# A change to a kernel

A Trainium2 kernel in raw Bass. Each change is traced through the code before it is run; then its result is given, and at the end why.

## The inputs

From the reference program:

~~~python
kernel_name = 'mk_xattn_ffn_d1_seqx_r8_1ece05'
~~~

The reference program's inputs, by name, type and shape:

~~~text
x: float32 [16, 256, 128]
ctx_768: float32 [16, 64, 96]
L0_xattn_Wq: float32 [128, 128]
L0_xattn_bq: float32 [128]
L0_xattn_Wk: float32 [96, 128]
L0_xattn_bk: float32 [128]
L0_xattn_Wv: float32 [96, 128]
L0_xattn_bv: float32 [128]
L0_xattn_Wo: float32 [128, 128]
L0_xattn_bo: float32 [128]
L0_ffn_gate_w: float32 [64, 128]
L0_ffn_gate_bias: float32 [64]
L0_ffn_eg_w: float32 [64, 64, 128]
L0_ffn_eu_w: float32 [64, 64, 128]
L0_ffn_ed_w: float32 [64, 128, 64]
L0_ffn_sg_w: float32 [128, 128]
L0_ffn_su_w: float32 [128, 128]
L0_ffn_sd_w: float32 [128, 128]
~~~

## The kernel

This version passes the check below. Parts that the changes do not touch are left out, as marked.

~~~python
from contextlib import ExitStack
import numpy as np
import concourse.bass as bass
from concourse import mybir
F32 = mybir.dt.float32
BF16 = mybir.dt.bfloat16
I32 = mybir.dt.int32
U32 = mybir.dt.uint32
ALU = mybir.AluOpType
ACT = mybir.ActivationFunctionType
AX = mybir.AxisListType
P = 128
B = 16
TPB = 2
TOK = TPB * P
KV = 64
D = 128
DC = 96
NH = 16
DH = D // NH
HP = NH // 2
VW = 32
PARTS = 3
BIAS_STEPS = 1 + PARTS ** 2
RG = 4
HR = NH // RG
CHUNK = 2 * TOK
E = 64
INTER = 64
G = 8
TOPK = 6
QUAD = 4
SLOTS = 4
YS_SLOTS = 4
U = P // 2
MOST_OPENED = TOK // U
HALVES = P // U
PAGES = (2 * E + B * TOK * TOPK // U) // HALVES
SPLIT = B - 3
SPLIT_UNITS = E + SPLIT * TOK * TOPK // U
NQ = PAGES // QUAD
OLD_PAGES = SPLIT_UNITS // HALVES
NEW_PAGES = PAGES - OLD_PAGES
HELD = E // (HALVES * QUAD)
SPLIT_QUAD = SPLIT_UNITS // HALVES // QUAD
UNIT_TILES = (SPLIT_UNITS - E + P - 1) // P
CODES = HALVES * P // (HALVES * QUAD)
FILL = B * TOK * TOPK // P // B
OLD_FILLS = 1 + OLD_PAGES // FILL
FILLS = OLD_FILLS + 1 + NEW_PAGES // FILL
FIRST_SUM = (E // HALVES + FILL) // QUAD + 4
STORE_BEHIND = SLOTS + 2
FIRST_STORE = FIRST_SUM + 2 * TPB + STORE_BEHIND
GATHERS_A_QUAD = TOPK // 2
FIRST_BEAT = FIRST_SUM - 6
LANDED_AT = FIRST_SUM - 3
MOST_A_QUAD = 4
AT_ONCE = 4
SHARED_FIRST = 2
CODES_AT = 2
SHARED_AT = FIRST_SUM - 3
SCALE = 1.0 / float(np.sqrt(DH))
EPS = 1e-5
BIG = 3.0e38
TAKEN = -1.0e38
ROUTE_STEPS = 18
PLACE_STEPS = 19
VBUFS = 3
X_PIECES = ((0, 1), (1, 2), (2, 4), (4, 8), (8, 12), (12, 16))
CTX_PIECES = ((0, 1), (1, 2), (2, 6), (6, 16))
UPFRONT = 5
MADE = 9
XN2_SLOTS = 6
A_BATCH = TPB * TOPK
SENT_A_TURN = 10
HELD_BACK = 5
def build(nc, x, ctx_cols, wq, bq, wk, bk, wv, bv, wo, bo, gate_cols, gate_bias, expert_gu, expert_d, shared_gu, shared_d, out, old_pages, new_pages, old_results, new_results):
    with ExitStack() as ctx:
        def sb(name, shape, dt=F32):
            return ctx.enter_context(nc.sbuf_tensor(name, shape, dt))
        def ps(name, cols):
            return ctx.enter_context(nc.psum_tensor(name, [P, cols], F32))
        def sem(name):
            return ctx.enter_context(nc.semaphore(name))
        bank_s = ps("bank_s", RG * CHUNK)
        bank_q = ps("bank_q", 512)
        bank_o = ps("bank_o", 512)
        bank_r = ps("bank_r", 512)
        bank_w = ps("bank_w", 512)
        chunk = [bank_s[:, c * CHUNK:(c + 1) * CHUNK] for c in range(RG)]
        xt_ps = [bank_s[:, i * 512:(i + 1) * 512] for i in range(2)]
        gu_ps = [bank_s[:, i * 512:(i + 1) * 512] for i in range(2, 4)]
        w_gu = sb("w_gu", [P, E, 2 * INTER])
        w_d = sb("w_d", [HALVES * INTER, E, D])
        sgu_t = sb("sgu_t", [D, 2 * P])
        sg_t, su_t = sgu_t[:, 0:P], sgu_t[:, P:2 * P]
        sd_t = sb("sd_t", [P, D])
        x_all = sb("x_all", [P, B * TOK])
        xb = sb("xb", [P, B * TPB, D])
        ident = sb("ident", [P, P])
        before = sb("before", [P, P])
        before_h = sb("before_h", [P, P], BF16)
        ones_h = sb("ones_h", [P, P], BF16)
        head_mask = sb("head_mask", [P, NH])
        mask_r = sb("mask_r", [P, HR])
        below = sb("below", [P, HR])
        half_mask = sb("half_mask", [P, 2])
        iota_e = sb("iota_e", [P, E])
        zeros = sb("zeros", [P, E])
        wq_s = sb("wq_s", [D, D])
        wk_s = sb("wk_s", [DC, D])
        wv_s = sb("wv_s", [DC, D])
        wo_s = sb("wo_s", [D, D])
        bq_s = sb("bq_s", [D, 1])
        bqs_s = sb("bqs_s", [D, 1])
        bk_s = sb("bk_s", [D, 1])
        bv_s = sb("bv_s", [D, 1])
        bv_rep = sb("bv_rep", [D, P])
        bo_s = sb("bo_s", [P, D])
        bias_s = sb("bias_s", [P, TPB * D])
        bias_rest = sb("bias_rest", [P, TPB * D])
        bias_h = sb("bias_h", [P, TPB * D], BF16)
        row_h = sb("row_h", [P, P], BF16)
        gw_t = sb("gw_t", [D, E])
        gb_s = sb("gb_s", [P, E])
        gb_half = sb("gb_half", [P, E])
        bkm_s = sb("bkm_s", [P, HR])
        minus_half = sb("minus_half", [P, 2 * TPB])
        empty = sb("empty", [P, FILL, D])
        st1 = sb("st1", [P, TPB, 6])
        mv = sb("mv", [P, 2 * TPB, 2])
        mv1, mv2 = mv[:, 0:TPB, :], mv[:, TPB:, :]
        ve = sb("ve", [P, 2 * TPB])
        nmr = [sb(f"nmr{i}", [P, 2 * TPB]) for i in range(2)]
        rstd = [sb(f"rstd{i}", [P, 2 * TPB]) for i in range(2)]
        st2 = sb("st2", [P, TPB, 6])
        xn = sb("xn", [P, TPB, D])
        xn_t = sb("xn_t", [P, TOK])
        q_t = [sb(f"q_t{i}", [P, TOK]) for i in range(2)]
        k_exp = [sb(f"k_exp{i}", [P, HR * KV]) for i in range(2)]
        v_s = [sb(f"v_s{i}", [P, HP, VW]) for i in range(VBUFS)]
        minus_max = sb("minus_max", [P, TPB, P])
        q_less = [sb(f"q_less{u}", [P, TOK]) for u in range(2)]
        p_t = sb("p_t", [P, RG, CHUNK])
        o_raw = sb("o_raw", [P, 2, TOK])
        rsum = sb("rsum", [P, TPB * NH])
        o_s = sb("o_s", [P, TPB * NH, DH])
        o_t = sb("o_t", [P, TOK])
        xn2 = [sb(f"xn2_{i}", [P, TPB, D]) for i in range(XN2_SLOTS)]
        sig = sb("sig", [P, TPB, E])
        score = sb("score", [P, TPB, E])
        grp = sb("grp", [P, TPB, G + 4])
        grp_top = sb("grp_top", [P, TPB, 8])
        grp_rep = sb("grp_rep", [P, TPB, G + 4])
        msk = sb("msk", [P, TPB, E + 2])
        msk_rep = sb("msk_rep", [P, TPB, E + 2])
        top = sb("top", [P, TPB, 8])
        top_at = sb("top_at", [P, TPB, 8], U32)
# ... lines 159 to 183 left out
        unit = sb("unit", [P, UNIT_TILES])
        at_or_under = sb("at_or_under", [P, SPLIT, E], BF16)
        opened_by = sb("opened_by", [P, UNIT_TILES + 1])
        batches_by = sb("batches_by", [P, UNIT_TILES + 1])
# ... lines 188 to 241 left out
        def line(ap):
            return ap.rearrange("(a n) -> a n", a=1)
        def col(ap):
            return ap.rearrange("(p a) -> p a", a=1)
        def pages_before(b):
            return (E if b < SPLIT else 2 * E) // HALVES + FILL * (b + 1)
        def quads_before(b):
            return pages_before(b) // QUAD
        def fills_before(b):
            if b < SPLIT:
                return 1 + (pages_before(b) - OLD_PAGES % FILL + FILL - 1) // FILL
            return OLD_FILLS + 1 + (pages_before(b) - OLD_PAGES - NEW_PAGES % FILL + FILL - 1) // FILL
        def quad_in(both, q):
            new = q >= SPLIT_QUAD
            at = q - SPLIT_QUAD if new else q
            return both[new][at:at + 1, :, :, :]
        def held(q):
            for start in (0, SPLIT_QUAD):
                if start <= q < start + HELD:
                    return HALVES * QUAD * (q - start)
            return None
        def read_before(q):
            return sum(held(i) is None for i in range(q))
        def code_of(q, half):
            n = q - HELD if q < SPLIT_QUAD else UNIT_TILES * (CODES // HALVES) + q - SPLIT_QUAD - HELD
            return codes[0:1, HALVES * n + half:HALVES * n + half + 1]
        def shared_of(q):
            b, odd = divmod(q - SHARED_AT, 2)
            b += SHARED_FIRST
            return (b, odd) if SHARED_FIRST <= b < B else (None, None)
        def on(n):
            return 0 <= n < B
        def norms(b):
            return slice(0 if on(b + 3) else TPB, 2 * TPB if on(b - 2) else TPB)
        def any_norm(b):
            return on(b + 3) or on(b - 2)
        FIRST_BODY, BODIES_END = -3, B + 3
        def filling(b):
            return 1 <= b <= 2
        block = ctx.enter_context(nc.Block())
        @block.sync
        def _(sp):
            def load_x(i):
                part = slice(TPB * X_PIECES[i][0], TPB * X_PIECES[i][1])
                sp.dma_start(xb[:, part, :], x_v[:, part, :]).then_inc(x_in[i], 16)
            def load_ctx(i):
                part = slice(CTX_PIECES[i][0], CTX_PIECES[i][1])
                sp.dma_start(ctx_t[:, part, :], ctx_cols[:, part, :]).then_inc(ctx_in[i], 16)
            def load_experts(w):
                part = slice(4 * w, 4 * w + 4)
                sp.dma_start(w_gu[:, part, :], expert_gu[:, part, :]).then_inc(experts_in, 16)
                sp.dma_start(w_d[0:INTER, part, :], expert_d[:, part, :]).then_inc(experts_in, 16)
                last = w == B - 1
                sp.dma_start(w_d[INTER:2 * INTER, 4 * w:4 * w + 4 - last, :], expert_d[:, 4 * w + 1:4 * w + 5 - last, :]).then_inc(experts_in, 16)
                if last:
                    sp.dma_start(w_d[INTER:2 * INTER, E - 1:E, :], expert_d[:, 0:1, :]).then_inc(experts_in, 16)
# ... lines 298 to 331 left out
            def pages_complete(batches):
                for i in range(XN2_SLOTS):
                    sp.wait_ge(scattered[i], 16 * A_BATCH * ((batches - i + XN2_SLOTS - 1) // XN2_SLOTS))
            def store_results(q):
                j = q % SLOTS
                sp.wait_ge(y_ready, q + 1)
                sp.dma_start(quad_in(results_v, q).rearrange("a p g h -> (a p) g h"), y_s[j][:, :, :]).then_inc(y_out[j], 16)
            def store(b):
                sp.wait_ge(summed, TPB * (b + 1))
                sp.dma_start(out_v[:, b * TPB:(b + 1) * TPB, :], xb[:, b * TPB:(b + 1) * TPB, :]).then_inc(out_done, 16)
            stored = 0
            for q in range(NQ):
                j = q % SLOTS
                if q == 0:
                    pages_complete(SPLIT)
                if q == SPLIT_QUAD:
                    pages_complete(B)
                if q >= SLOTS:
                    sp.wait_ge(pxt_done, q - SLOTS + 1)
                sp.dma_start(pg[j][:, :, :], quad_in(pages_v, q).rearrange("a p g h -> (a p) g h")).then_inc(page_in[j], 16)
                if q >= STORE_BEHIND:
                    store_results(q - STORE_BEHIND)
                if q == FIRST_STORE + 2 * TPB * stored:
                    store(stored)
                    stored += 1
            for q in range(NQ - STORE_BEHIND, NQ):
                store_results(q)
            for b in range(stored, B):
                store(b)
            sp.wait_ge(out_done, 16 * B)
        @block.gpsimd
        def _(pool):
            pool.memset(ident[:, :], 0.0).then_inc(zeroed, 1)
            pool.memset(head_mask[:, :], 1.0).then_inc(zeroed, 1)
            pool.wait_ge(zeroed, 2)
            pool.affine_select(out=ident[:, :], in_=ident[:, :], compare_op=ALU.not_equal, fill=1.0, base=0,
                               pattern=[[-1, P]], channel_multiplier=1).then_inc(ident_made, 1)
            pool.affine_select(out=head_mask[:, :], in_=head_mask[:, :], compare_op=ALU.is_ge, fill=0.0, base=0,
                               pattern=[[-DH, NH]], channel_multiplier=1).then_inc(halved, 1)
            pool.wait_ge(halved, 1)
            pool.affine_select(out=head_mask[:, :], in_=head_mask[:, :], compare_op=ALU.is_ge, fill=0.0, base=DH - 1,
                               pattern=[[DH, NH]], channel_multiplier=-1).then_inc(made, 1)
            pool.memset(before[:, :], 1.0).then_inc(zeroed, 1)
            pool.memset(zeros[:, :], 0.0).then_inc(made, 1)
            pool.memset(minus_half[:, :], -0.5).then_inc(made, 1)
            pool.memset(grp[:, :, G:], BIG).then_inc(made, 1)
            pool.memset(msk[:, :, E:], BIG).then_inc(made, 1)
            pool.wait_ge(zeroed, 3)
            pool.affine_select(out=before[:, :], in_=before[:, :], compare_op=ALU.is_ge, fill=0.0, base=-1,
                               pattern=[[1, P]], channel_multiplier=-1).then_inc(made, 1)
            pool.iota(iota_e[:, :], [[1, E]], base=0, channel_multiplier=0,
                      allow_small_or_imprecise_dtypes=True).then_inc(made, 1)
            pool.iota(base2[:, :], [[U, E]], base=U, channel_multiplier=0,
                      allow_small_or_imprecise_dtypes=True).then_inc(made, 1)
            pool.iota(unit[:, :], [[P, UNIT_TILES]], base=E, channel_multiplier=1,
                      allow_small_or_imprecise_dtypes=True).then_inc(made, 1)
            for i in range(VBUFS):
                pool.memset(v_s[i][:, :, :], 0.0).then_inc(values_zeroed, 1)
            def inverse_deviations(b):
                part = norms(b)
                pool.wait_ge(ve_done, b + 4)
                if b >= FIRST_BODY + 2:
                    if on(b + 3):
                        pool.wait_ge(xn_ready, TPB * (b + 2))
                    if b >= 4:
                        pool.wait_ge(xn2_ready, TPB * (b - 3))
                pool.tensor_tensor(rstd[b % 2][:, part], ve[:, part], minus_half[:, part], ALU.pow).then_inc(rstd_done, 1)
            def scatter(n, t, k):
                if t == 0 and k == 0:
                    pool.wait_ge(place_ready, n + 1)
                    pool.wait_ge(xn2_ready, TPB * (n + 1))
                    pool.wait_ge(prefilled, 16 * fills_before(n))
                pool.indirect_dma_start(out=(new_pages if n >= SPLIT else old_pages)[:, :], out_offset=bass.IndirectOffsetOnAxis(
                    ap=place_i[:, TPB * n + t, k:k + 1], axis=0), in_=xn2[n % XN2_SLOTS][:, t, :],
                    in_offset=None).then_inc(scattered[n % XN2_SLOTS], 16)
            def sent_by(b):
                return max(0, SENT_A_TURN * (b - 2) - HELD_BACK)
            def scatters(first, after):
                for i in range(first, after):
                    n, place = divmod(i, A_BATCH)
                    scatter(n, place // TOPK, place % TOPK)
            def beat(q, part):
                if q >= NQ:
                    return
                if part == 0:
                    pool.wait_ge(act_ready, q + 1)
                elif part == 1:
                    pool.wait_ge(pxt_ready, min(q + 2, NQ))
                elif part == 2:
                    pool.wait_ge(h_ready, HALVES * (q + 1))
                else:
                    pool.wait_ge(y_ready, q)
            def turn_beat(b, i):
                if i == 0 and on(b + 2):
                    pool.wait_ge(xts_ready, b + 3)
                elif i == 1 and on(b - 1):
                    pool.wait_ge(raw_ready, b)
                elif i == 2 and on(b - 2):
                    pool.wait_ge(xn2_ready, TPB * (b - 2) + 1)
                elif i == 3 and on(b - 2):
                    pool.wait_ge(x2t_ready, b - 1)
                elif i in (4, 5) and on(b):
                    pool.wait_ge(p_ready, RG * b + 2 * i - 7)
                elif i == 6 and on(b - 2):
                    pool.wait_ge(sig_ready, b - 1)
                elif i == 7 and on(b + 2):
                    pool.wait_ge(kexp_ready, HR * (b + 2) + 2)
                elif i == 8 and on(b - 1):
                    pool.wait_ge(ot_ready, b)
                elif i == 9 and on(b + 2):
                    pool.wait_ge(vblk_ready, 2 * (b + 3))
            for b in range(FIRST_BODY - 1, BODIES_END):
                for i in range(sent_by(b - 1), sent_by(b)):
                    turn_beat(b, i - sent_by(b) + SENT_A_TURN)
                    scatters(i, i + 1)
                if any_norm(b + 1):
                    inverse_deviations(b + 1)
            scatters(sent_by(BODIES_END - 1), SPLIT * A_BATCH + AT_ONCE)
            for i in range(SPLIT * A_BATCH + AT_ONCE, B * A_BATCH):
                beat(*divmod(i - SPLIT * A_BATCH - AT_ONCE, MOST_A_QUAD))
                scatters(i, i + 1)
            def gather_beat(step):
                late, late_part = divmod(step, MOST_A_QUAD)
                q, part = divmod(step, GATHERS_A_QUAD)
                if LANDED_AT + late > FIRST_BEAT + q:
                    beat(LANDED_AT + late, late_part)
                else:
                    beat(FIRST_BEAT + q, (0, 2, 3)[part])
            def gather(n):
                landed = quads_before(n // TPB)
                done = (new_results[0:(landed - SPLIT_QUAD) * QUAD * P, :] if n // TPB >= SPLIT
                        else old_results[0:landed * QUAD * P, :])
                if n % TPB == 0:
                    for j in range(SLOTS):
                        pool.wait_ge(y_out[j], 16 * ((landed - j + SLOTS - 1) // SLOTS))
                if n >= YS_SLOTS:
                    pool.wait_ge(summed, n - YS_SLOTS + 1)
                for k in range(TOPK):
                    gather_beat(TOPK * n + k)
                    pool.indirect_dma_start(out=ys[n % YS_SLOTS][:, k, :], out_offset=None, in_=done,
                                            in_offset=bass.IndirectOffsetOnAxis(ap=place_i[:, n, k:k + 1], axis=0)
                                            ).then_inc(ys_in[n % YS_SLOTS], 16)
            for n in range(TPB * B):
                gather(n)
        @block.scalar
        def _(act):
            for dst, src in ((wq_s, wq), (wk_s, wk)):
                act.dma_start(dst[:, :], src).then_inc(proj_in, 16)
            for dst, src in ((bq_s, bq), (bk_s, bk)):
                act.dma_start(dst[:, :], col(src)).then_inc(qk_bias_in, 16)
            act.dma_start(wo_s[:, :], wo).then_inc(out_in, 16)
            act.dma_start(bv_s[:, :], col(bv)).then_inc(out_in, 16)
            act.dma_start(bo_s[:, :], line(bo).to_broadcast([P, D])).then_inc(out_in, 16)
            act.dma_start(gb_s[:, :], line(gate_bias).to_broadcast([P, E])).then_inc(gate_in, 16)
            def copy(dst, src):
                return act.activation(dst, src, ACT.Copy)
            def transposed_x(n):
                act.wait_ge(xt_done, n + 1)
                copy(xn_t[:, :], bank_q[:, 0:TOK]).then_inc(xts_ready, 1)
            def evacuate_qk(n):
                act.wait_ge(qkv_done, n + 1)
                act.activation(q_t[n % 2][:, :], bank_q[:, 0:TOK], ACT.Identity, bias=bqs_s[:, 0:1], scale=SCALE).then_inc(q_ready, 1)
                for i in range(HR):
                    act.activation(k_exp[n % 2][:, i * KV:(i + 1) * KV], bank_q[:, TOK:TOK + KV], ACT.Identity,
                                   bias=bkm_s[:, i:i + 1], scale=mask_r[:, i:i + 1]).then_inc(kexp_ready, 1)
            def transposed_x2(n):
                act.wait_ge(x2t_done, n + 1)
                copy(x_all[:, n * TOK:(n + 1) * TOK], bank_r[:, 0:TOK]).then_inc(x2t_ready, 1)
            def exps(b):
                if b > 0:
                    act.wait_ge(pv_done, b)
                for c in range(RG):
                    act.wait_ge(chunk_done, RG * b + c + 1)
                    act.activation(p_t[:, c, :], chunk[c], ACT.Exp).then_inc(p_ready, 1)
            def copy_raw(b):
                act.wait_ge(pv_done, b + 1)
                copy(o_raw[:, :, :].rearrange("p s q -> p (s q)"), bank_o[:, :]).then_inc(raw_ready, 1)
            def transposed_o(b):
                act.wait_ge(ot_done, b + 1)
                copy(o_t[:, :], bank_o[:, 0:TOK]).then_inc(ot_ready, 1)
            def half_tanh(n):
                act.wait_ge(logit_done, n + 1)
                act.activation(sig[:, :, :].rearrange("p t e -> p (t e)"), bank_r[:, TOK:TOK + TPB * E], ACT.Tanh,
                               scale=0.5).then_inc(sig_ready, 1)
            def evacuate_v(n):
                if n >= VBUFS:
                    act.wait_ge(pv_done, n - VBUFS + 1)
                for h in range(2):
                    rows = slice(h * KV, (h + 1) * KV)
                    copy(v_s[n % VBUFS][rows, :, h * (DH + 1):h * (DH + 1) + DH],
                         bank_q[rows, TOK + KV:TOK + KV + D].rearrange("p (a h d) -> p a h d", h=2, d=DH)[
                             :, :, h, :]).then_inc(vblk_ready, 1)
            def normalise(n, tile, dst, side, at, done):
                act.wait_ge(nmr_done, at + 4)
                for t in range(TPB):
                    c = tile + t
                    act.activation(dst[:, t, :], xb[:, TPB * n + t, :], ACT.Identity, bias=nmr[side][:, c:c + 1],
                                   scale=rstd[side][:, c:c + 1]).then_inc(done, 1)
            def normalise_x(n, side):
                normalise(n, 0, xn, side, n - 3, xn_ready)
            def normalise_x2(n, side):
                if n >= XN2_SLOTS:
                    act.wait_ge(scattered[n % XN2_SLOTS], 16 * A_BATCH * (n // XN2_SLOTS))
                normalise(n, TPB, xn2[n % XN2_SLOTS], side, n + 2, xn2_ready)
            def copy_ranks(n):
                act.wait_ge(ranks_done, n + 1)
                act.wait_ge(placed, PLACE_STEPS * n)
                copy(ranks[:, :, :].rearrange("p a e -> p (a e)"), bank_r[:, 0:(TPB + 1) * E]).then_inc(ranks_ready, 1)
            def body(b):
                side = b % 2
                if filling(b):
                    if on(b - 3):
                        copy_ranks(b - 3)
                    if on(b - 2):
                        normalise_x2(b - 2, side)
                    transposed_x(b + 2)
                    if on(b - 2):
                        transposed_x2(b - 2)
                    copy_raw(b - 1)
                    if on(b - 2):
                        half_tanh(b - 2)
                    transposed_o(b - 1)
                    exps(b)
                    evacuate_qk(b + 2)
                else:
                    if on(b + 2):
                        transposed_x(b + 2)
                    if on(b - 1):
                        copy_raw(b - 1)
                    if on(b - 3):
                        copy_ranks(b - 3)
                    if on(b - 2):
                        normalise_x2(b - 2, side)
                    if on(b - 2):
                        transposed_x2(b - 2)
                    if on(b):
                        exps(b)
                    if on(b - 2):
                        half_tanh(b - 2)
                    if on(b + 2):
                        evacuate_qk(b + 2)
                    if on(b - 1):
                        transposed_o(b - 1)
                if on(b + 2):
                    evacuate_v(b + 2)
                if on(b + 3):
                    normalise_x(b + 3, side)
            body(FIRST_BODY)
            act.wait_ge(dve_made, 2)
            act.wait_ge(values_zeroed, VBUFS)
            body(FIRST_BODY + 1)
            for b in range(FIRST_BODY + 2, BODIES_END):
                body(b)
            def page_x(q):
                act.wait_ge(pxt_done, q + 1)
                copy(pxt[q % 2][:, :], xt_ps[q % 2]).then_inc(pxt_ready, 1)
            def page_result(q):
                j = q % SLOTS
                act.wait_ge(y_done, q + 1)
                if q >= SLOTS:
                    act.wait_ge(y_out[j], 16 * (q // SLOTS))
                copy(y_s[j][:, :, :], y_ps[q % 2][:, :].rearrange("p (g h) -> p g h", g=QUAD)).then_inc(y_ready, 1)
            upper_experts = {}
            def fetch_gu_upper(q):
                act.wait_ge(codes_ready, 1)
                v = nc.values_load(code_of(q, 1), engines=(mybir.EngineType.Activation,), min_val=0,
                                   max_val=E ** QUAD - 1,
                                   skip_runtime_bounds_check_because="it packs four results of max_index over E experts")
                upper_experts[q] = [(v // E ** g) % E for g in range(QUAD)]
                if q >= 2:
                    act.wait_ge(gu_done, q - 1)
                for g, e in enumerate(upper_experts[q]):
                    copied = copy(gu_now[q % 2][:, g, 1, :], w_gu[:, bass.ds(e, 1), :].rearrange("p e i -> p (e i)"))
                copied.then_inc(gu_upper, 1)
            def fetch_d_upper(q):
                if q >= 3:
                    act.wait_ge(y_done, q - 2)
                for g, e in enumerate(upper_experts.pop(q)):
                    copied = copy(d_now[q % 3][INTER:2 * INTER, g, :],
                                  w_d[INTER:2 * INTER, bass.ds((e + (E - 1)) % E, 1), :].rearrange("p e h -> p (e h)"))
                copied.then_inc(d_upper, 1)
            def quad(q):
                act.wait_ge(gu_done, q + 1)
                if q > 0:
                    act.wait_ge(h_ready, HALVES * q)
                act.activation(s_act[:, :, :, :].rearrange("p g h t -> p (g h t)"), gu_ps[q % 2][0:INTER, :], ACT.Silu).then_inc(act_ready, 1)
                if q + 1 < NQ:
                    page_x(q + 1)
                b, odd = shared_of(q)
                if b is not None and not odd:
                    shared(b)
                if q > 0:
                    page_result(q - 1)
                if q + 2 < NQ and held(q + 2) is None:
                    fetch_gu_upper(q + 2)
                    fetch_d_upper(q + 2)
            def shared(b):
                act.wait_ge(sh_in, b + 1)
                if b >= 2:
                    act.wait_ge(sh_ready, b - 1)
                act.activation(sh_act[b % 2][:, :], sh_bank[b % 2][:, 0:TOK], ACT.Silu).then_inc(sh_silu, 1)
            act.wait_ge(experts_in, 48 * B + 16)
            page_x(0)
            for b in range(SHARED_FIRST):
                shared(b)
            for q in range(NQ):
                quad(q)
            page_result(NQ - 1)
        @block.vector
        def _(dve):
            dve.memset(empty[:, :, :], 0.0).then_inc(empty_ready, 1)
            dve.wait_ge(made, MADE)
            dve.memset(fill[:, :], 0.0)
            dve.memset(ones_h[:, :], 1.0)
            dve.memset(ones_e[:, :], 1.0)
            dve.memset(first_page[:, :], float(E))
            dve.tensor_copy(iota_h[:, :], iota_e[:, :])
            digit_at = ident[:, :].rearrange("p (q g h) -> p q g h", g=QUAD, h=HALVES)
            for g in range(QUAD):
                if g == 0:
                    dve.tensor_copy(digits[:, :, :], digit_at[:, :, 0, :]).then_inc(digits_made, 1)
                else:
                    dve.wait_ge(digits_made, g)
                    dve.scalar_tensor_tensor(out=digits[:, :, :], in0=digit_at[:, :, g, :], scalar=float(E ** g), in1=digits[:, :, :],
                                             op0=ALU.mult, op1=ALU.add).then_inc(digits_made, 1)
            for j in range(2):
                dve.memset(h_t[j][:, :, :, :], 0.0).then_inc(h_zeroed, 1)
            dve.memset(minus_max[:, :, :], 0.0)
            for r in range(RG):
                rows = slice(r * VW, (r + 1) * VW)
                dve.tensor_copy(below[rows, :].rearrange("p (u v) -> p u v", u=2),
                                ident[rows, r * VW:(r + 1) * VW].rearrange("p (u s) -> p u s", u=2)[:, :, 0:2])
            for u in range(2):
                dve.tensor_reduce(mask_r[:, 2 * u:2 * u + 2], head_mask[:, :].rearrange("p (r u v) -> p u v r", r=RG, u=2)[:, 1 - u, :, :],
                                  AX.X, ALU.add).then_inc(masks_made, 1)
            dve.wait_ge(masks_made, 2)
            for u in range(2):
                dve.tensor_tensor(half_mask[:, u:u + 1], mask_r[:, 2 - 2 * u:3 - 2 * u], mask_r[:, 3 - 2 * u:4 - 2 * u], ALU.add)
            for r in range(PARTS):
                rows = slice(r * VW, (r + 1) * VW)
                made_rows = dve.tensor_copy(row_h[rows, :], ident[rows, r * VW:r * VW + 1].to_broadcast([VW, P]))
            made_rows.then_inc(dve_made, 1)
            def x_tile(i):
                return xb[:, bass.ds(i, 1), :].rearrange("p t h -> p (t h)")
            def stats(n, t, st, st_done):
                dve.bn_stats(st[:, t, :], x_tile(TPB * n + t)).then_inc(st_done, 1)
            def aggregate(st, mv, mv_done):
                for t in range(TPB):
                    dve.bn_aggr(mv[:, t, :], st[:, t, :]).then_inc(mv_done, 1)
            def maxima(b, j):
                dve.tensor_reduce(minus_max[:, j, :].rearrange("p (r u s) -> p r u s", r=RG, u=2)[:, :, :, 0:2],
                                  bank_s[:, :].rearrange("p (r t u v k) -> p r t u v k", r=RG, t=TPB, u=2, k=KV)[:, :, j, :, :, :], AX.X,
                                  ALU.max, negate=True).then_inc(mx_done, 1)
            def routing(n, fillers):
                at = {}
                def chained(name, ins):
                    at[name] = len(at) + 1
                    ins.then_inc(route, 1)
                def after(name):
                    dve.wait_ge(route, n * ROUTE_STEPS + at[name])
                def filler():
                    if fillers:
                        fillers.pop(0)()
                dve.wait_ge(sig_ready, n + 1)
                chained("score", dve.scalar_tensor_tensor(out=score[:, :, :], in0=sig[:, :, :], scalar=0.5,
                                                          in1=gb_half[:, :].unsqueeze(1).to_broadcast([P, TPB, E]),
                                                          op0=ALU.mult, op1=ALU.add))
                after("score")
                chained("groups", dve.tensor_reduce(grp[:, :, 0:G], score[:, :, :].rearrange("p t (g e) -> p t g e", g=G),
                                                    AX.X, ALU.max))
                after("groups")
                filler()
                for t in range(TPB):
                    chained(("top_groups", t), dve.max(grp_top[:, t, :], grp[:, t, :]))
                filler()
                after(("top_groups", 1))
                filler()
                for t in range(TPB):
                    chained(("kept", t), dve.match_replace(grp_rep[:, t, :], grp_top[:, t, :], grp[:, t, :], -BIG))
                for t in range(TPB):
                    after(("kept", t))
                    chained(("masked", t), dve.scalar_tensor_tensor(
                        out=msk[:, t, 0:E].rearrange("p (g e) -> p g e", g=G),
                        in0=grp_rep[:, t, 0:G].unsqueeze(2).to_broadcast([P, G, E // G]), scalar=TAKEN,
                        in1=score[:, t, :].rearrange("p (g e) -> p g e", g=G), op0=ALU.is_lt, op1=ALU.mult))
                filler()
                after(("masked", 1))
                filler()
                for t in range(TPB):
                    chained(("top", t), dve.max(top[:, t, :], msk[:, t, :]))
                after(("top", 1))
                chained("sum", dve.tensor_reduce(wsum[:, :], top[:, :, 8 - TOPK:8], AX.X, ALU.add))
                for t in range(TPB):
                    chained(("chosen", t), dve.match_replace(msk_rep[:, t, :], top[:, t, :], msk[:, t, :], -BIG))
                    chained(("index", t), dve.max_index(top_at[:, t, :], top[:, t, :], msk[:, t, :]))
                after("sum")
                chained("divisor", dve.tensor_scalar(wsum[:, :], wsum[:, :], 1e-8, None, ALU.add))
                after(("chosen", 1))
                dve.tensor_scalar(chosen[:, :, :], msk_rep[:, :, 0:E], TAKEN, None, ALU.is_lt).then_inc(chosen_ready, 1)
                after("divisor")
                chained("factor", dve.reciprocal(wsum[:, :], wsum[:, :]))
                after("factor")
                chained("weight", dve.tensor_tensor(weight[:, TPB * n:TPB * (n + 1), :], top[:, :, 8 - TOPK:8],
                                                    wsum[:, :].unsqueeze(2).to_broadcast([P, TPB, TOPK]), ALU.mult))
                assert len(at) == ROUTE_STEPS
            places_at = {}
            def place_step(n, name, ins):
                places_at.setdefault(name, len(places_at) + 1)
                ins.then_inc(placed, 1)
            def after_place_step(n, name):
                dve.wait_ge(placed, PLACE_STEPS * n + places_at[name])
            nothing = lambda: None
            def find_rows(n, midway):
# ... lines 745 to 748 left out
                if n > 0:
                    dve.wait_ge(placed, PLACE_STEPS * n)
                if n == SPLIT:
                    dve.memset(fill[:, :], 0.0).then_inc(fresh, 1)
                    dve.tensor_scalar(base2[:, :], iota_e[:, :], 1.0, float(U), ALU.add, ALU.mult).then_inc(fresh, 1)
# ... lines 754 to 764 left out
                for m in range(2, MOST_OPENED + 1):
# ... lines 766 to 768 left out
                    after(("opens", m))
                last_page = first_page[:, :] if n in (0, SPLIT) else next_page[:, n - 1, E - 1:E]
                chained("pages", dve.tensor_tensor_scan(next_page[:, n, :], opens[:, :], zeros[:, :], last_page, ALU.add, ALU.add))
                chained("fill", dve.scalar_tensor_tensor(out=fill[:, :], in0=opens[:, :], scalar=-float(U),
# ... lines 773 to 783 left out
                chained("on", dve.scalar_tensor_tensor(out=base2[:, :], in0=opens[:, :], scalar=float(U), in1=base2[:, :],
                                                       op0=ALU.mult, op1=ALU.add))
# ... lines 786 to 793 left out
            def pick_rows(n):
                after_place_step(n, "row")
                if n > 0:
                    dve.wait_ge(place_ready, n)
                place_step(n, "pick", dve.tensor_tensor(picked[:, :, :, :], is_expert[:, :, :, :],
                                                        row[:, :, :].unsqueeze(2).to_broadcast([P, TPB, TOPK, E]), ALU.mult))
                assert len(places_at) == PLACE_STEPS
            def places_to_int(n):
                after_place_step(n, "pick")
                with nc.allow_low_precision(reason="one row of at most 2 ** 15 and zeros are exact in float32"):
                    dve.tensor_reduce(place_i[:, TPB * n:TPB * (n + 1), :], picked[:, :, :, :], AX.X, ALU.add).then_inc(place_ready, 1)
            pv = bank_o[:, :].rearrange("p (a e) -> p a e", e=VW)[:, :, 0:2 * (DH + 1)].rearrange("p a (v e) -> p a v e", e=DH + 1)
            def sum_inverse(b):
                dve.wait_ge(back_done, b + 1)
                dve.reciprocal(rsum[:, :].rearrange("p (a v) -> p a v", v=2), pv[:, :, :, DH]).then_inc(rsum_done, 1)
            def divide_by_sum(b):
                dve.wait_ge(rsum_done, b + 1)
                dve.tensor_tensor(o_s[:, :, :].rearrange("p (a v) d -> p a v d", v=2), pv[:, :, :, 0:DH],
                                  rsum[:, :].rearrange("p (a v) -> p a v", v=2).unsqueeze(3).to_broadcast([P, TPB * HP, 2, DH]),
                                  ALU.mult).then_inc(o_ready, 1)
            def add_attention(b):
                dve.wait_ge(wo_done, b + 1)
                xt = xb[:, bass.ds(TPB * b, TPB), :]
                dve.tensor_tensor(xt, bank_o[:, TOK:2 * TOK].rearrange("p (t h) -> p t h", h=D), xt, ALU.add).then_inc(x2_done, 1)
            def residual_stats(n):
                for t in range(TPB):
                    stats(n, t, st2, st2_done)
            def first_stats(n, t):
                for i, (start, after) in enumerate(X_PIECES):
                    if n == start and t == 0:
                        dve.wait_ge(x_in[i], 16)
                if t == 0 and n > 0:
                    dve.wait_ge(mv1_done, TPB * n)
                stats(n, t, st1, st1_done)
# ... lines 828 to 836 left out
            def shifts(b):
                part = norms(b)
                dve.wait_ge(rstd_done, b + 4)
                dve.scalar_tensor_tensor(out=nmr[b % 2][:, part], in0=mv[:, part, 0], scalar=-1.0, in1=rstd[b % 2][:, part],
                                         op0=ALU.mult, op1=ALU.mult).then_inc(nmr_done, 1)
            def both_maxima(b):
                dve.wait_ge(scores_done, b + 1)
                for j in range(TPB):
                    maxima(b, j)
            def less_max(b):
                dve.wait_ge(mxt_done, b + 1)
                for u in range(2):
                    dve.scalar_tensor_tensor(out=q_less[u][:, :], in0=bank_s[:, RG * CHUNK - TOK:], scalar=half_mask[:, u:u + 1],
                                             in1=q_t[b % 2][:, :], op0=ALU.mult, op1=ALU.add).then_inc(less_ready, 1)
# ... lines 851 to 943 left out
            dve.tensor_scalar(gb_half[:, :], gb_s[:, :], 0.5, None, ALU.add)
            for b in range(FIRST_BODY + 3, BODIES_END):
                body(b)
            def count_units():
                for c in range(UNIT_TILES + 1):
                    batches, tile = (slice(0, SPLIT), c) if c < UNIT_TILES else (slice(SPLIT, B), 0)
                    size = batches.stop - batches.start
                    if c > 0:
# ... lines 952 to 962 left out
            def keep_codes():
                dve.wait_ge(codes_done, 1)
                dve.tensor_copy(codes[:, :], bank_w[0:1, 0:(UNIT_TILES + 1) * CODES]).then_inc(codes_ready, 1)
# ... lines 966 to 977 left out
            def fetch_d_lower(q):
                if q >= 3:
                    dve.wait_ge(y_done, q - 2)
                for g, e in enumerate(lower_experts.pop(q)):
                    copied = dve.tensor_copy(d_now[q % 3][0:INTER, g, :],
                                             w_d[0:INTER, bass.ds(e, 1), :].rearrange("p e h -> p (e h)"))
                copied.then_inc(d_lower, 1)
# ... lines 985 to 994 left out
            def combine_next(q):
                n, odd = divmod(q - FIRST_SUM, 2)
                if n >= 0 and not odd:
                    combine(n)
            def quad(q):
                dve.wait_ge(act_ready, q + 1)
                if q >= 2:
                    dve.wait_ge(y_done, q - 1)
                for h in range(HALVES):
                    dve.tensor_tensor(h_t[q % 2][h * INTER:(h + 1) * INTER, :, h, :],
                                      gu_ps[q % 2][INTER:2 * INTER, :].rearrange("p (g h t) -> p g h t", g=QUAD, h=HALVES)[:, :, h, :],
                                      s_act[:, :, h, :], ALU.mult).then_inc(h_ready, 1)
                if q == 0:
                    for b in range(SHARED_FIRST):
                        shared_sum(b)
                    count_units()
                if q == CODES_AT + 1:
                    keep_codes()
                if q + 2 < NQ and held(q + 2) is None:
                    fetch_gu_lower(q + 2)
                    fetch_d_lower(q + 2)
                b, odd = shared_of(q)
                if b is not None:
                    shared_sum(b) if odd else shared_product(b)
                combine_next(q)
            def shared_product(b):
                dve.wait_ge(sh_silu, b + 1)
                if b >= 2:
                    dve.wait_ge(sh_done, b - 1)
                dve.tensor_tensor(sh_h[b % 2][:, :], sh_bank[b % 2][:, TOK:2 * TOK], sh_act[b % 2][:, :],
                                  ALU.mult).then_inc(sh_ready, 1)
            def shared_sum(b):
                dve.wait_ge(sh_done, b + 1)
                xt = xb[:, bass.ds(TPB * b, TPB), :]
                dve.tensor_tensor(xt, sh_bank[b % 2][:, 0:TOK].rearrange("p (t h) -> p t h", h=D), xt, ALU.add).then_inc(sh_added, 1)
# ... lines 1030 to 1039 left out
        def _(pe):
            def transposes(outs, ins, done):
                for o, i in zip(outs, ins):
                    k = i.shape[0]
                    last = pe.transpose(o, i, ident[0:k, 0:k])
                last.then_inc(done, 1)
            def mm(dst, w, v):
                return pe.matmul(dst, w, v, start=True, stop=True)
            def transpose_x(n):
                pe.wait_ge(xn_ready, TPB * (n + 1))
                if n > 0:
                    pe.wait_ge(q_ready, n)
                    pe.wait_ge(kexp_ready, HR * n)
                    pe.wait_ge(vblk_ready, 2 * n)
                transposes([bank_q[:, t * P:(t + 1) * P] for t in range(TPB)], [xn[:, t, :] for t in range(TPB)], xt_done)
# ... lines 1055 to 1064 left out
            def transpose_x2(n):
                pe.wait_ge(xn2_ready, TPB * (n + 1))
                pe.wait_ge(ranks_ready, n)
                transposes([bank_r[:, t * P:(t + 1) * P] for t in range(TPB)], [xn2[n % XN2_SLOTS][:, t, :] for t in range(TPB)], x2t_done)
            def logits(n):
                pe.wait_ge(x2t_ready, n + 1)
                if n == 0:
                    pe.wait_ge(gate_in, 32)
                for t in range(TPB):
                    last = mm(bank_r[:, TOK + t * E:TOK + (t + 1) * E], x_all[:, n * TOK + t * P:n * TOK + (t + 1) * P], gw_t[:, :])
                last.then_inc(logit_done, 1)
            def count_choosers(n):
                pe.wait_ge(chosen_ready, n + 1)
                mm(bank_r[:, 0:E], before_h[:, :], chosen[:, 0, :])
                pe.matmul(bank_r[:, E:2 * E], before_h[:, :], chosen[:, 1, :], start=True, stop=False)
                pe.matmul(bank_r[:, E:2 * E], ones_h[:, :], chosen[:, 0, :], start=False, stop=True)
                pe.matmul(bank_r[:, 2 * E:3 * E], ones_h[:, :], chosen[:, 0, :], start=True, stop=False)
                pe.matmul(bank_r[:, 2 * E:3 * E], ones_h[:, :], chosen[:, 1, :], start=False, stop=True).then_inc(ranks_done, 1)
# ... lines 1083 to 1092 left out
            def transpose_max(b):
                pe.wait_ge(mx_done, TPB * (b + 1))
                transposes([bank_s[:, RG * CHUNK - TOK + t * P:RG * CHUNK - TOK + (t + 1) * P] for t in range(TPB)],
                           [minus_max[:, t, :] for t in range(TPB)], mxt_done)
            def products(b, c, u):
                rows = slice(c * VW, (c + 1) * VW)
                return mm(chunk[c][:, u * TOK:(u + 1) * TOK], k_exp[b % 2][rows, u * P:(u + 1) * P], q_less[u][rows, :])
            def shifted_scores(b):
                pe.wait_ge(less_ready, 2 * b + 1)
                for c in range(RG - 1):
                    products(b, c, 0)
                pe.wait_ge(less_ready, 2 * b + 2)
                products(b, RG - 1, 0)
                for c in range(RG):
                    products(b, c, 1).then_inc(chunk_done, 1)
# ... lines 1108 to 1119 left out
            def transpose_back(b):
                pe.wait_ge(raw_ready, b + 1)
                transposes([bank_o[:, i * P:(i + 1) * P] for i in range(2 * TPB)],
                           [o_raw[:, i % 2, (i // 2) * P:(i // 2 + 1) * P] for i in range(2 * TPB)], back_done)
            def transpose_o(b):
                pe.wait_ge(o_ready, b + 1)
                o_flat = o_s[:, :, :].rearrange("p h d -> p (h d)")
                transposes([bank_o[:, t * P:(t + 1) * P] for t in range(TPB)],
                           [o_flat[:, t * P:(t + 1) * P] for t in range(TPB)], ot_done)
            def out_projection(b):
                pe.wait_ge(ot_ready, b + 1)
                rows = slice(0, PARTS * VW)
                pe.matmul(bank_o[:, TOK:TOK + TPB * D], row_h[rows, :], bias_h[rows, :], start=True, stop=False)
                for t in range(TPB):
                    last = pe.matmul(bank_o[:, TOK + t * D:TOK + (t + 1) * D], o_t[:, t * P:(t + 1) * P], wo_s[:, :],
                                     start=False, stop=t == TPB - 1)
                last.then_inc(wo_done, 1)
# ... lines 1137 to 1140 left out
                transpose_x(b + 2)
                if on(b - 2):
                    transpose_x2(b - 2)
                    logits(b - 2)
                transpose_back(b - 1)
                transpose_max(b)
                transpose_o(b - 1)
                shifted_scores(b)
                out_projection(b - 1)
                project(b + 2)
                scores(b + 1)
            def body(b):
                if filling(b):
                    filling_body(b)
                    return
                if on(b - 1):
                    values(b - 1)
                if on(b + 2):
                    transpose_x(b + 2)
                if on(b - 3):
                    count_choosers(b - 3)
                if on(b - 1):
                    transpose_back(b - 1)
                if on(b):
                    transpose_max(b)
                if on(b - 2):
                    transpose_x2(b - 2)
                if on(b):
                    shifted_scores(b)
                if on(b - 2):
                    logits(b - 2)
                if on(b + 2):
                    project(b + 2)
                if on(b + 1):
                    scores(b + 1)
                if on(b - 1):
                    transpose_o(b - 1)
                    out_projection(b - 1)
            pe.wait_ge(ident_made, 1)
            body(FIRST_BODY)
            body(FIRST_BODY + 1)
            pe.wait_ge(bvrep_ready, 1)
            for t in range(TPB):
                last = mm(bank_o[:, t * D:(t + 1) * D], bv_rep[:, :], wo_s[:, :])
            last.then_inc(bias_done, 1)
            pe.wait_ge(dve_made, 2)
            for b in range(FIRST_BODY + 2, BODIES_END):
                body(b)
            def page_x(q):
                j = q % SLOTS
                pe.wait_ge(page_in[j], 16 * (q // SLOTS + 1))
                transposes([xt_ps[q % 2][:, g * P:(g + 1) * P] for g in range(QUAD)], [pg[j][:, g, :] for g in range(QUAD)],
                           pxt_done)
            def gate_up(q):
                pe.wait_ge(pxt_ready, q + 1)
                first = held(q)
                if first is None:
                    pe.wait_ge(gu_lower, read_before(q) + 1)
                    pe.wait_ge(gu_upper, read_before(q) + 1)
                for u in range(HALVES * QUAD):
                    g, h = divmod(u, HALVES)
                    gu = gu_now[q % 2][:, g, h, :] if first is None else w_gu[:, first + u, :]
                    last = mm(gu_ps[q % 2][:, u * U:(u + 1) * U], gu, pxt[q % 2][:, u * U:(u + 1) * U])
                last.then_inc(gu_done, 1)
            def down(q):
                pe.wait_ge(h_ready, HALVES * (q + 1))
                first = held(q)
                if first is None:
                    pe.wait_ge(d_lower, read_before(q) + 1)
                    pe.wait_ge(d_upper, read_before(q) + 1)
                if q >= 2:
                    pe.wait_ge(y_ready, q - 1)
                for g in range(QUAD):
                    d = d_now[q % 3][:, g, :] if first is None else w_d[:, first + HALVES * g, :]
                    last = mm(y_ps[q % 2][:, g * D:(g + 1) * D], h_t[q % 2][:, g, :, :].rearrange("p h t -> p (h t)"), d)
                last.then_inc(y_done, 1)
            def shared_gate_up(b):
                cols = slice(b * TOK, (b + 1) * TOK)
                if b >= 2:
                    pe.wait_ge(sh_added, b - 1)
                    pe.wait_ge(codes_ready, 1)
                mm(sh_bank[b % 2][:, 0:TOK], sg_t[:, :], x_all[:, cols])
                mm(sh_bank[b % 2][:, TOK:2 * TOK], su_t[:, :], x_all[:, cols]).then_inc(sh_in, 1)
            def shared_down(b):
                pe.wait_ge(sh_ready, b + 1)
                for t in range(TPB):
                    end = mm(sh_bank[b % 2][:, t * D:(t + 1) * D], sh_h[b % 2][:, t * P:(t + 1) * P], sd_t[:, :])
                end.then_inc(sh_done, 1)
            def pack_codes():
                pe.wait_ge(counted, 2 * (UNIT_TILES + 1) + 1)
                pe.wait_ge(sh_added, SHARED_FIRST)
                pe.wait_ge(digits_made, QUAD)
                for c in range(UNIT_TILES + 1):
                    last = mm(bank_w[0:1, c * CODES:(c + 1) * CODES], unit_expert[:, c:c + 1], digits[:, :, :].rearrange("p q h -> p (q h)"))
                last.then_inc(codes_done, 1)
            pe.wait_ge(p_ready, RG * B)
            pe.wait_ge(x2_done, B)
            pe.wait_ge(ranks_ready, B)
            pe.wait_ge(shared_in, 32)
            pe.wait_ge(vblk_ready, 2 * B)
            page_x(0)
            for b in range(SHARED_FIRST):
                shared_gate_up(b)
            pe.wait_ge(h_zeroed, 2)
            pe.wait_ge(experts_in, 48 * B + 16)
            for q in range(NQ):
                gate_up(q)
                if q + 1 < NQ:
                    page_x(q + 1)
                b, odd = shared_of(q)
                if b is not None and not odd:
                    shared_gate_up(b)
                if b is not None and odd:
                    shared_down(b)
                if q > 0:
                    down(q - 1)
                if q == CODES_AT:
                    pack_codes()
                if q == 0:
                    for b in range(SHARED_FIRST):
                        shared_down(b)
            down(NQ - 1)
INPUTS = ["x", "ctx_768", "L0_xattn_Wq", "L0_xattn_bq", "L0_xattn_Wk", "L0_xattn_bk", "L0_xattn_Wv", "L0_xattn_bv",
          "L0_xattn_Wo", "L0_xattn_bo", "L0_ffn_gate_w", "L0_ffn_gate_bias", "L0_ffn_eg_w", "L0_ffn_eu_w",
          "L0_ffn_ed_w", "L0_ffn_sg_w", "L0_ffn_su_w", "L0_ffn_sd_w"]
def kernel(**inputs):
    import concourse.bacc as bacc
    from concourse.bass_utils import run_bass_kernel_spmd
    nc = bacc.Bacc("TRN2", target_bir_lowering=False, num_devices=1)
    w = {name.replace("L0_xattn_", "").replace("L0_ffn_", ""): np.asarray(inputs[name]) for name in INPUTS}
    ctx_cols = w["ctx_768"].transpose(2, 0, 1)
    layouts = {
        "x": w["x"], "ctx_cols": np.concatenate([ctx_cols, ctx_cols], axis=2),
        "wq": w["Wq"], "bq": w["bq"], "wk": w["Wk"], "bk": w["bk"], "wv": w["Wv"], "bv": w["bv"], "wo": w["Wo"], "bo": w["bo"],
        "gate_cols": w["gate_w"].T, "gate_bias": w["gate_bias"],
        "expert_gu": np.concatenate([w["eg_w"], w["eu_w"]], axis=1).transpose(2, 0, 1),
        "expert_d": w["ed_w"].transpose(2, 0, 1),
        "shared_gu": np.concatenate([w["sg_w"], w["su_w"]], axis=0).T, "shared_d": w["sd_w"].T}
    arrays, args = {}, []
    for name, a in layouts.items():
        a = np.ascontiguousarray(a)
        arrays[f"in_{name}"] = a
        args.append(nc.dram_tensor(f"in_{name}", a.shape, mybir.dt.from_np(a.dtype), kind="ExternalInput").ap())
    args.append(nc.dram_tensor("out_x", (B, TOK, D), F32, kind="ExternalOutput").ap())
    args += [nc.dram_tensor(f"{age}_{what}", (n * P, D), F32, kind="Internal").ap()
             for what in ("pages", "results") for age, n in (("old", OLD_PAGES), ("new", NEW_PAGES))]
    build(nc, *args)
    return run_bass_kernel_spmd(nc, [arrays], core_ids=[0]).results[0]["out_x"]
~~~

## The check

Each version is built for the chip and then run in the instruction-level simulator with its race detector on. The run must end, and the outputs must be finite and agree with the reference within bounds. A version can fail by a data race, a semaphore race, a deadlock, NaN or inf, wrong values, a read of memory that it has not written, or a refusal by the build. The simulator fills memory that was never written with NaN and refuses most reads of bytes that still belong to an earlier tile. The race detector takes semaphore waits and drains, with what follows from them, as order. Queue order serves between TensorE's matmuls and transposes, except in the row-tile case below; on another engine it does not order a compute instruction's write after an earlier compute instruction's read, whatever the distance. It also counts as data races, when nothing orders them, two engines on one PSUM bank and 32-partition quadrant, reads included; two matmuls from different row tiles of one tiling mode into one bank and quadrant; and two Pool instructions in which different Q7 cores both read or both write the same 16 partitions, the cores being counted from each operand's start partition. A wait on an engine's compute instruction covers its earlier compute instructions. Most reads of SBUF or PSUM bytes last written under another tensor's name are refused, padding included.

## Change 1, to the kernel above

~~~diff
--- before.py
+++ after.py
@@ -36,7 +36,7 @@
 MOST_OPENED = TOK // U
 HALVES = P // U
 PAGES = (2 * E + B * TOK * TOPK // U) // HALVES
-SPLIT = B - 3
+SPLIT = B - 4
 SPLIT_UNITS = E + SPLIT * TOK * TOPK // U
 NQ = PAGES // QUAD
 OLD_PAGES = SPLIT_UNITS // HALVES
@@ -631,9 +631,9 @@
                     act.wait_ge(sh_ready, b - 1)
                 act.activation(sh_act[b % 2][:, :], sh_bank[b % 2][:, 0:TOK], ACT.Silu).then_inc(sh_silu, 1)
             act.wait_ge(experts_in, 48 * B + 16)
-            page_x(0)
             for b in range(SHARED_FIRST):
                 shared(b)
+            page_x(0)
             for q in range(NQ):
                 quad(q)
             page_result(NQ - 1)
@@ -1238,9 +1238,9 @@
             pe.wait_ge(ranks_ready, B)
             pe.wait_ge(shared_in, 32)
             pe.wait_ge(vblk_ready, 2 * B)
-            page_x(0)
             for b in range(SHARED_FIRST):
                 shared_gate_up(b)
+            page_x(0)
             pe.wait_ge(h_zeroed, 2)
             pe.wait_ge(experts_in, 48 * B + 16)
             for q in range(NQ):
~~~

### Trace

1. The diff, hunk by hunk.
 - Hunk 1: SPLIT goes from 13 to 12. It touches OLD_PAGES, NEW_PAGES, SPLIT_QUAD, the fill counts, `codes` indices, `at_or_under`, the four DRAM tensors, Pool's scatter ranges and the `scattered` waits.
 - Hunk 2: ACT runs `shared(0)`, `shared(1)` before `page_x(0)` (`sh_in`, `sh_silu`, `pxt_done`, `pxt_ready`).
 - Hunk 3: PE runs `shared_gate_up(0)`, `shared_gate_up(1)` before `page_x(0)` (`sh_bank`, `xt_ps[0]`).

2. Constants. Each batch gives 256*6/64 = 24 units. SPLIT_UNITS = 64+288 = 352, OLD_PAGES = 176, NEW_PAGES = 80, SPLIT_QUAD = 44, NQ = 64. UNIT_TILES = (288+127)//128 = 3, as before. `fills_before(11)` = 1+179//12 = 15 = OLD_FILLS, and `fills_before(15)` = 16+83//12 = 22 = FILLS. Both remainders modulo FILL remain 8. The prefill code is left out, so its pacing is not judged.

3. Do the codes still fit? Old read quads 8..43 give n = 0..35, below 48. New read quads 52..63 give n = 48..59, so the last column is 119 of 128. The new side has 4*24 = 96 units, inside one tile of 128. `at_or_under` shrinks. Closed by `(UNIT_TILES + 1) * CODES`.

4. Do the gathers remain in bounds and free of a cycle? Batch 11 lands at 176/4 = 44 quads, giving 44*512 = 22528 rows, exactly old_results. Batch 12 lands at 220/4 = 55, leaving 11 new quads. Quad 54 is stored when SP loads q = 60, while gather 24 has its nominal place in DVE's `combine_next` at q = 15+48 = 63. SP's earlier `store` calls stop at batch 8 (q = 57). Batch 15 lands at 64, giving 20 quads, or 80 pages. No cycle appears in the printed lines.

5. Does the shared move form a cycle or collide? PE needs only earlier waits for `shared_gate_up(0)` and `(1)`; both increment `sh_in`, which ACT awaits. PE then awaits `page_in[0]` and produces `pxt_done`, which ACT awaits next. `x_all` was already awaited through `x2t_ready` in `logits`. The printed waits on `p_ready`, `x2_done`, `ranks_ready` and `vblk_ready` precede the moved calls. The binding of `sh_bank` is left out. No printed line shows a fault here.

6. Pool's scatters. BODIES_END = 19 and `sent_by(b)` = 10*(b-2)-5. `sent_by(17)` = 145 and `sent_by(18)` = 155, so the body at b = 18 sends i = 145..154. Next comes `scatters(sent_by(BODIES_END - 1), SPLIT * A_BATCH + AT_ONCE)`. Formerly that was range(155, 160); now it is range(155, 148), which is empty. The following loop is `range(SPLIT * A_BATCH + AT_ONCE, B * A_BATCH)` = 148..191. Are scatters 148..154 issued twice? Yes: `sent_by` does not use SPLIT, and nothing skips the overlap. Batch 12 sends its places 4..10 twice.

7. What do seven extra scatters do to the semaphore? Batches 0, 6 and 12 share `scattered[0]`. Batches 0 and 6 bring it to 384. Batch 12 should add 12*16 to reach 576, but 19 DMAs now increment it, for a total of 688. SP at q = 44 calls `pages_complete(16)`, waiting for 16*12*((16+5)//6) = 576. Scatters 144..154 are eleven increments; repeated scatter 148 is a twelfth. By its count alone the wait could therefore be met without i = 155, or without other members of the nineteen. By that count alone, different increments could satisfy it.

8. Does a beat close this? The repeated i = 148 follows `beat(0, 0)`, `act_ready >= 1`. That follows page quad 0, whose `pages_complete(12)` asks only for 384 on `scattered[0]`, namely batches 0 and 6. No printed wait before the repeat requires the first batch-12 scatters to have landed. The Trainium skill's DMA page says two DMAs through one engine are not ordered and only completion semaphores tell. Data values repeat, since `xn2[0]` and `place_i` are unchanged, so finite wrong values are not forced.

9. Other slots. `pages_complete(12)` asks 384 on each slot. `normalise_x2(12)` first waits for 384 on slot 0, so batch 12 cannot feed that earlier wait; batches 13..15 are held likewise on slots 1..3. The fault is confined to slot 0 and the 576 wait.

10. Ranking. The duplicate scatters also write the same `new_pages` rows twice without a completion wait. That is a data race. However, ordinary scatters already write the same whole-tensor access without mutual waits, so a detector judging declared ranges would not single out the duplicates. The surplus over the 576 wait is present on every schedule. The forecast is a semaphore race on `scattered[0]`, with a DRAM data race the nearest alternative.

Verdict before the run: it fails with a semaphore race (chance of passing: 4 in 100).

### Result

The version failed with a data race.

~~~text
RaceCondition: Single-core race (core 0)
WRITE(new_pages) without proper synchronization with prior op WRITE(new_pages) that updates scattered0 to 464, but this WRITE only waited on scattered0 >= 384. Both are SDMA packets (numbered per (queue, engine) ring, over the whole run, in the order their producers registered them): prior is packet #148 on SWDGE queue 0 (qPoolDynamic) engine 0; current is packet #155 on SWDGE queue 0 (qPoolDynamic) engine 0: same ring (engine 0), but no packet from #148 up to (not including) #155 carries DMB or WB, and a bit on the later packet itself orders nothing before it. Remedy: DMB or WB on the earlier [cut]
Prior Instruction I-1178 :  PL DMACopy out=[dt.float32@new_pages_set:[[128, 10240], [1, 128]]] in=[dt.float32@xn2_0_set:[[256, 128], [1, 128]], dt.int32@place_i_set+148:[[192, 128], [1, 1]], R[Pool_last_index_1176]] queue=qPoolDynamic mode=Copy oob_is_err=True cce_op=AluOpType.bypass single_packet=False ant_dge_precooked=False  update:S[scattered0]+=16
Current Instruction I-1200 :  PL DMACopy out=[dt.float32@new_pages_set:[[128, 10240], [1, 128]]] in=[dt.float32@xn2_0_set:[[256, 128], [1, 128]], dt.int32@place_i_set+148:[[192, 128], [1, 1]], R[Pool_last_index_1198]] queue=qPoolDynamic mode=Copy oob_is_err=True cce_op=AluOpType.bypass single_packet=False ant_dge_precooked=False  update:S[scattered0]+=16
~~~

## Trying a fix

Step 6 found it. Packets #148 and #155 are scatter 148 (batch 12, t = 0, k = 4, `place_i_set+148`) and its repeat. 464 is 16 * 29; the repeat is only behind 384. The message's remedy is cut. The paced loop must start where sending stopped.

~~~diff
--- before.py
+++ after.py
@@ -447,7 +447,8 @@
                 if any_norm(b + 1):
                     inverse_deviations(b + 1)
-            scatters(sent_by(BODIES_END - 1), SPLIT * A_BATCH + AT_ONCE)
-            for i in range(SPLIT * A_BATCH + AT_ONCE, B * A_BATCH):
-                beat(*divmod(i - SPLIT * A_BATCH - AT_ONCE, MOST_A_QUAD))
+            paced_from = max(sent_by(BODIES_END - 1), SPLIT * A_BATCH + AT_ONCE)
+            scatters(sent_by(BODIES_END - 1), paced_from)
+            for i in range(paced_from, B * A_BATCH):
+                beat(*divmod(i - paced_from, MOST_A_QUAD))
                 scatters(i, i + 1)
             def gather_beat(step):
~~~

The paced loop now runs over 155..191, so all 192 scatters go out once and `scattered[0]` ends at 576, the count `pages_complete(B)` awaits. The 37 beats end at `beat(9, 0)`, well before quad 44 needs the new pages and before the first gather beat, `beat(12, 0)`. What stays open is the left-out code: prefill, unit counts, and the binding of `sh_bank`, which is now written before `page_in[0]` is awaited. That leaves a moderate risk. Chance of passing: 84 in 100.

The patched version passed the check.

By the printed ranges every scatter is now sent once, and the run shows that nothing else in the version trips the check, the left-out prefill and unit counts included; the patched version was not run on a chip. The patch cures the fault and keeps all three hunks, though the shared move was not tested alone. With these constants its `scatters` call is empty, and pacing starts at 155. No other printed range needs mending.

## Why change 1 failed

The DMA page of the Trainium skill supplies the rule: a shared ring does not order one DMA's write after another's, so before a second write of the same rows Pool must know the first complete, as by a wait on it. Before the change the paced loop began at 160, above `sent_by(18)`, so no scatter was repeated.

On a chip the reported pair writes identical bytes, so that overlap alone changes nothing. The surplus increments do weaken SP's wait for 576 on `scattered[0]`, taken alone. Its waits on slots 1 to 3 imply that 155 was issued and has landed: they take the full counts of later DMAs of the same queue, and by the DMA page each engine's increment lands only after its earlier writes. So the new pages come to no harm by it; not run.

The trace in hindsight. Steps 6 to 8 reached the cause with correct numbers. Step 10 misjudged the kind: "a detector judging declared ranges would not single out the duplicates". It assumed, without checking, that overlap is judged by the whole declared tensor. Had that been so, the passing kernel's twelve scatters of one batch, issued with no wait on one another's completion, would already have raced. They name distinct rows, whereas the repeat names the same ones.

Step 10 also ranked the 576 wait first. The double write is met when Pool issues the repeat after `beat(0, 0)`, far before SP reaches q = 44. The last sentence of step 9 is false for the same reason: the fault is not confined to the 576 wait, since the reported pair is two writes of `new_pages` and does not involve that wait.

Step 7 left out that `pages_complete(B)` also waits for 576 on slots 1 to 3, whose last scatters Pool issues after 155. So 155 has been issued by then. It has landed too, and so have the other batch 12 scatters, although 688 - 576 leaves room for seven of the nineteen: by the DMA page each engine's increment lands only after its earlier writes. The wait's looser count is a second weakness only when taken alone, not reported by the run. The patched version lacks it, since batch 12 then adds exactly 192.

To carry over. When a constant that bounds one issue range changes, recompute the adjoining range that does not use it and look for overlap or gap. Identical indices in two unordered scatters are a double write even where distinct-row scatters pass.
